# A change to a kernel

A Trainium2 kernel in raw Bass. Each change is traced through the code before it is run; then its result is given, and at the end why.

## The inputs

The reference program's inputs, by name, type and shape:

~~~text
x: float32 [32, 128, 128]
cond_1024: float32 [32, 128]
L0_cond_W_z: float32 [128, 128]
L0_cond_U_z: float32 [128, 128]
L0_cond_C_z: float32 [128, 128]
L0_cond_b_z: float32 [128]
L0_cond_W_r: float32 [128, 128]
L0_cond_U_r: float32 [128, 128]
L0_cond_C_r: float32 [128, 128]
L0_cond_b_r: float32 [128]
L0_cond_W: float32 [128, 128]
L0_cond_U: float32 [128, 128]
L0_cond_C: float32 [128, 128]
L0_cond_b: float32 [128]
L1_cond_router_w: float32 [8, 128]
L1_cond_router_t_w: float32 [8, 128]
L1_cond_router_bias: float32 [8]
L1_cond_sw1: float32 [256, 128]
L1_cond_sw3: float32 [256, 128]
L1_cond_sw2: float32 [128, 256]
L1_cond_rw1: float32 [8, 64, 128]
L1_cond_rw2: float32 [8, 128, 64]
L2_cond_base_up: float32 [128, 128]
L2_cond_base_down: float32 [128, 128]
L2_cond_ln_gamma: float32 [128]
L2_cond_ln_beta: float32 [128]
L2_cond_W1: float32 [128, 128]
L2_cond_bias1: float32 [128]
L2_cond_W2: float32 [128, 4096]
L2_cond_bias2: float32 [4096]
L3_cond_Wx: float32 [128, 128]
L3_cond_Wh: float32 [128, 128]
L3_cond_b: float32 [128]
~~~

## The kernel

This version passes the check below. Parts that the changes do not touch are left out, as marked.

~~~python
import concourse.bass as bass
from concourse import mybir
from contextlib import ExitStack
B, T, D = 32, 128, 128
NE, HR, HS = 8, 64, 256
R = 8
ST = 8
NC = T // ST
CB = ST * B
GB = 16
ROUTER_EPS = 1e-9
LN_EPS = 1e-5
EULER = 2.718281828459045
V_R, V_Z, V_H, V_T, V_B, V_END = 0, 128, 256, 384, 392, 520
# ... lines 15 to 20 left out
M_END = M_RB + 16
A_DOWN, A_UP, A_W1, A_GAMMA, A_BETA, A_BIAS1, A_BIAS2, A_WX, A_WH = 0, 128, 256, 384, 385, 386, 387, 419, 547
A_END = A_WH + 128
K_ID, K_HOT, K_MASK, K_LT = 0, 128, 128 + CB, 128 + CB + GB
K_END = K_LT + NE * NE
A1, B1, A2, B2 = range(4)
def recurrent_stack_kernel(nc, x_t, gru_pack, add_rows, cond_nat, moe_pack, ada_pack, w2_pack, const_pack, out_t):
# ... lines 28 to 30 left out
    with ctx:
# ... lines 32 to 35 left out
        def sem(name):
            return ctx.enter_context(nc.semaphore(name))
# ... lines 38 to 40 left out
        moe = sb("moe", [128, M_END])
        ada = sb("ada", [128, A_END])
# ... lines 43 to 45 left out
        hot = sb("hot", [96, CB], bf16)
        vparts = sb("vparts", [96, V_END], bf16)
# ... lines 48 to 52 left out
        x0_hi, x0_lo = sb("x0_hi", [128, CB], f32r), sb("x0_lo", [128, CB], f32r)
        filler = sb("filler", [128, 256], bf16)
        adapt = sb("adapt", [128, 4, B, R])
        adapt_t = sb("adapt_t", [128, 2, 2, 128])
# ... lines 57 to 59 left out
        neglog, expneg = sb("neglog", [128, 2 * NE]), sb("expneg", [128, 2, 2 * NE])
# ... lines 61 to 65 left out
        x0 = [sb(f"x0_{p}", [128, CB]) for p in range(2)]
        x1 = sb("x1", [128, CB])
        x2 = [sb(f"x2_{p}", [128, CB]) for p in range(2)]
        rnn = [sb(f"rnn{p}", [128, CB]) for p in range(2)]
        yout = [sb(f"yout{p}", [128, CB]) for p in range(2)]
        rgate, zgate, cand = sb("rgate", [128, B]), sb("zgate", [128, B]), sb("cand", [128, B])
        rh, keep, take = sb("rh", [128, B]), sb("keep", [128, B]), sb("take", [128, B])
        shared = sb("shared", [128, 2, CB])
        hid = sb("hid", [128, 4, CB])
# ... lines 75 to 80 left out
        proj = sb("proj", [128, 2, ST, GB])
        mid = sb("mid", [128, CB])
        ps_rh = [bank(f"ps_rh{p}") for p in range(2)]
        ps_z = [bank(f"ps_z{p}") for p in range(2)]
        ps_n = bank("ps_n")
        ps_a, ps_b, ps_c = bank("ps_a"), bank("ps_b"), bank("ps_c")
        s_cond_w, s_gru, s_rows, s_cond, s_moe, s_ada, s_const, s_h30 = (
# ... lines 88 to 91 left out
        y_stored = [sem(f"y_stored{p}") for p in range(2)]
# ... lines 93 to 105 left out
        n_mm, n_ready = sem("rnn_mm"), sem("rnn_ready")
        x_hi_ready, x_lo_ready, x0_hi_ready, x0_lo_ready = (sem(n) for n in ("x_high", "x_low", "x0_high", "x0_low"))
        x0_ready, router_mm, neg_ready, exp_ready, sum_ready, gate_chain, gates_ready = (sem(n) for n in (
            "x0_ready", "router_mm", "neg_logits_ready", "exp_ready", "exp_plus_one_ready", "gates_chain",
            "gates_ready"))
        sw1_mm, sw3_mm, sig_ready, sa_ready, shared_ready = (sem(n) for n in (
            "sw1_mm", "sw3_mm", "sigmoid_ready", "silu_ready", "shared_hidden_ready"))
        even_ready = sem("even_gates_ready")
        wide_ready = sem("gates_wide_half")
        rw1_mm, gelu_ready, gate_tp, hid_ready = (sem(n) for n in (
            "rw1_mm_half", "gelu_half", "gates_transposed_half", "hidden_half"))
        moe_mm, x1_ready = sem("moe_out_mm"), sem("x1_ready")
        u_mm, um_ready, pre_mm, mid_ready = (sem(n) for n in (
# ... lines 119 to 124 stand in the diff
            return slice(s * B, (s + n) * B)
        score, biased, rank = sel[:, 0], sel[:, 1], sel[:, 2]
        by_e = biased.unsqueeze(3).broadcast_to([128, 2, NE, NE])
        by_j = biased.unsqueeze(2).broadcast_to([128, 2, NE, NE])
        above, at_least, beats = pair[:, 0], pair[:, 1], pair[:, 2]
        chosen, picked, scaled_gates, even_gates = (gmask[:, n] for n in range(4))
# ... lines 131 to 139 stand in the diff
        GATE_STEPS, OTHER = 17, 13
        RNN_EARLY = 3
        def RNN_STEP(c, s):
            return c * ST + (s + RNN_EARLY - 3 * ST)
        def run_iterations(iteration, eng):
            for c in range(FIRST_LOOP):
                iteration(c // 2, c % 2)
# ... lines 147 to 154 stand in the diff
        def of_parity(h, p, lag):
            return h + (p - lag) // 2 + 1
        block = ctx.enter_context(nc.Block())
        @block.sync
        def _(sp):
            sp.dma_start(gru[:, 0:G_W], gru_pack[:, 0:G_W]).then_inc(s_cond_w, 16)
            sp.dma_start(xin[0][:, :], x_t[:, 0:CB]).then_inc(x_loaded[0], 16)
            sp.dma_start(gru[:, G_W:G_END], gru_pack[:, G_W:G_END]).then_inc(s_gru, 16)
            sp.dma_start(xin[1][:, :], x_t[:, CB:2 * CB]).then_inc(x_loaded[1], 16)
            sp.dma_start(rnn[1][:, cols(ST - 1)], gru_pack[:, 0:B]).then_inc(s_h30, 16)
            sp.dma_start(ada[:, :], ada_pack).then_inc(s_ada, 16)
            for m in range(4):
                sp.dma_start(w2[:, m], w2_pack[:, m]).then_inc(s_w2[m], 16)
            sp.dma_start(moe[:, :], moe_pack).then_inc(s_moe, 16)
            def iteration(h, p):
                c = 2 * h + p
                if has(c, -1) and not (isinstance(c, int) and c == 0):
                    sp.wait_ge(x0_ready, c)
                    sp.dma_start(xin[1 - p][:, :], x_t[:, bass.ds(c * CB + CB, CB)]).then_inc(x_loaded[1 - p], 16)
                if has(c, 3):
# ... lines 175 to 182 stand in the diff
                pool.wait_ge(x_hi_ready, k + 1)
                pool.tensor_tensor(x_lo[:, :], xin[p][:, :], x_hi[:, :].bitcast(f32),
                                   ALU.subtract).then_inc(x_lo_ready, 1)
            pool.memset(filler[:, :], 0.0).then_inc(s_fill, 1)
            pool.memset(hist[1][:, cols(ST - 1)], 0.0).then_inc(h_zero, 1)
# ... lines 188 to 195 left out
            pool.tensor_scalar(u_scaled[:, 0:2 * D], gru[:, G_U:G_U + 2 * D], 0.5, None, ALU.mult).then_inc(u_ready, 1)
# ... lines 197 to 201 left out
            def iteration(h, p):
                c = 2 * h + p
                if has(c, 1):
                    pool.wait_ge(neg_ready, c)
                    pool.tensor_tensor(expneg[:, 0, :], euler[:, :], neglog[:, :], ALU.pow).then_inc(exp_ready, 1)
                    pool.wait_ge(exp_ready, c)
                    pool.tensor_tensor(expneg[:, 1, :], expneg[:, 0, :], ones_wide[:, :], ALU.add).then_inc(sum_ready, 1)
                if has(c, 0) and has(c, -1):
                    low_x(c + 1, 1 - p)
                if has(c, 1):
                    pool.wait_ge(gate_chain, (c - 1) * (GATE_STEPS - 1) + OTHER + 1)
                    pool.tensor_tensor(even_gates, chosen, wide(other), ALU.mult).then_inc(even_ready, 1)
                if has(c, 3):
                    pool.wait_ge(x2_ready, c - 2)
                    pool.wait_ge(n_ready, c * ST - 2 * ST)
                    need(pool, y_stored[1 - p], 16 * of_parity(h, p, 5))
# ... lines 218 to 229 stand in the diff
            mm(ps_b[0:96, 0:V_B], gru[:, G_COND:G_COND + 96], gru[:, G_C:G_C + V_B], start=True,
               stop=True).then_inc(v_mm, 1)
            keep_warm(WARM_SPLIT // 2)
            pe.wait_ge(ln_dve, LN_OUT)
            pe.wait_ge(s_const, 16)
            nc.tensor.transpose(ps_c[:, 0:B], lnbuf[:, 3, :], ident[0:B, 0:B]).then_inc(ln_tp, 1)
            keep_warm(WARM_SPLIT // 2)
            def high_product(out, w, s_hi, first):
                mm(out, w, s_hi, start=first, stop=False, skip_group_check=True)
            def high_products(out, w_hi, w_lo, s_hi, first):
# ... lines 240 to 272 left out
            def adapter_mm(part_rank):
# ... lines 274 to 281 left out
                last = mm(bank_m[:, r * B:(r + 1) * B], w2[:, m, r, :], adah[:, 3, :], start=True, stop=True)
                if r == R - 1:
                    last.then_inc(w_mm, 1)
            def setup(c, s, slot):
# ... lines 286 to 290 left out
                if c == 0:
                    first = sum(ADAPTER_MM[:2 * s + slot])
                    for part_rank in range(first, first + ADAPTER_MM[2 * s + slot]):
                        adapter_mm(part_rank)
                if (c, s, slot) == (1, 1, 0):
                    pe.wait_ge(w_out, 4)
                    for k, m in enumerate((A1, B2)):
                        for g in range(2):
                            last = nc.tensor.transpose(ps_a[:, (2 * k + g) * 128:(2 * k + g + 1) * 128],
                                                       adapt[:, m, g * GB:(g + 1) * GB, :], ident)
                    last.then_inc(t_mm, 1)
            def group(t, g):
                return t.rearrange("p (t b) -> p t b", b=B)[:, :, g * GB:(g + 1) * GB]
            def down_product(c):
                pe.wait_ge(x1_ready, c - 1)
                mm(ps_a[:, 0:CB], ada[:, A_DOWN:A_DOWN + D], x1[:, :], start=True, stop=False, skip_group_check=True)
            def low_rank(part, src, done):
                for g in range(2):
                    last = mm(ps_a[:, CB + g * 128:CB + (g + 1) * 128], adapt[:, part, g * GB:(g + 1) * GB, :],
                              group(src[:, :], g), start=False, stop=True, skip_group_check=True)
                last.then_inc(done, 1)
            def u_product():
                low_rank(A2, x1, u_mm)
            def v_product():
                low_rank(B1, mid, v_product_mm)
            def add_low_rank(c, masked, k, done):
                pe.wait_ge(masked, c - 1)
                for g in range(2):
                    last = mm(group(ps_a[:, 0:CB], g), adapt_t[:, k, g, :], proj[:, g], start=False, stop=True,
                              skip_group_check=True)
                last.then_inc(done, 1)
            def up_product_of_mid(c):
                pe.wait_ge(mid_ready, c - 1)
                mm(ps_a[:, 0:CB], ada[:, A_UP:A_UP + D], mid[:, :], start=True, stop=False, skip_group_check=True)
            def router(c, p):
                pe.wait_ge(x0_ready, c)
                if isinstance(c, int) and c == 1:
                    pe.wait_ge(s_moe, 16)
                    pe.wait_ge(v_ready, 4)
                for k in range(2):
                    tile = slice(k * 128, (k + 1) * 128)
                    mm(ps_b[:, k * NE:(k + 1) * NE], x0[1 - p][:, tile], moe[:, M_RT:M_RT + NE],
                       start=True, stop=False)
                    last = mm(ps_b[:, k * NE:(k + 1) * NE], hot[:, tile], vparts[:, V_T:V_T + NE],
                              start=False, stop=True)
                last.then_inc(router_mm, 1)
            def up_high(out, part, k):
                w = slice(k * 128, (k + 1) * 128)
                high_products(out[:, part * CB:(part + 1) * CB], up_hi[:, w], up_lo[:, w], x0_hi[:, :], part == 0)
            def up_low(out, part, k):
                return low_product(out[:, part * CB:(part + 1) * CB], up_hi[:, k * 128:(k + 1) * 128], x0_lo[:, :])
            def gates_by_row(half):
                out, wide = (ps_c, ps_b)[half], gates_wide[half]
                for k in range(2):
                    for tile in range(2):
                        last = nc.tensor.transpose(
# ... lines 347 to 365 stand in the diff
                        v_product()
                if has(c, 1):
                    if s == 0:
                        router(c, p)
                    if s == 1:
                        pe.wait_ge(x0_lo_ready, c)
                        up_low(ps_c, 0, 0)
                    if s == 2:
                        up_low(ps_b, 0, 2)
                        up_high(ps_b, 1, 3)
                        up_low(ps_b, 1, 3).then_inc(sw3_mm, 1)
                    if s == 3:
                        pe.wait_ge(sa_ready, c)
                        up_high(ps_c, 0, 4)
                    if s == 4:
# ... lines 381 to 384 left out
                        up_low(ps_b, 1, 7).then_inc(rw1_mm, 1)
                    if s == 5:
                        need(pe, x2_ready, c - 1)
                        moe_down(0, 0)
                        moe_down(0, 1)
                    if s == 6:
                        pe.wait_ge(wide_ready, 2 * c - 1)
                        pe.wait_ge(gelu_ready, 2 * c - 1)
                        gates_by_row(0)
                    if s == 7:
                        pe.wait_ge(hid_ready, 2 * c - 1)
# ... lines 396 to 417 stand in the diff
                if s != ST - RNN_EARLY:
                    second_recurrence(c, p, s)
                if has(c, 1):
                    if s == 0:
                        if isinstance(c, int) and c == 1:
                            pe.wait_ge(up_lo_ready, 2)
                        pe.wait_ge(x0_hi_ready, c)
                        up_high(ps_c, 0, 0)
                        up_high(ps_c, 1, 1)
                    if s == 1:
                        up_low(ps_c, 1, 1).then_inc(sw1_mm, 1)
                        pe.wait_ge(neg_ready, c)
# ... lines 430 to 475 left out
            def iteration(h, p):
                c = 2 * h + p
                for s in range(ST):
                    before = hist[p][:, cols(s - 1)] if s else hist[1 - p][:, cols(ST - 1)]
                    if has(c, 0):
                        if isinstance(c, int) and c * ST + s == 0:
                            pe.wait_ge(h_zero, 1)
                            pe.wait_ge(u_ready, 2)
                        need(pe, h_ready, c * ST + s)
                        mm(ps_rh[p][:, cols(s)], gate_u(0), before, start=False, stop=True,
                           skip_group_check=True).then_inc(r_mm, 1)
                        mm(ps_z[p][:, cols(s)], gate_u(1), before, start=False, stop=True,
                           skip_group_check=True).then_inc(z_mm, 1)
                    slot_a(h, p, c, s)
                    if has(c, 0):
                        pe.wait_ge(rh_ready, c * ST + s + 1)
                        mm(ps_rh[p][:, CB + s * B:CB + (s + 1) * B], gate_u(2), rh[:, :], start=False, stop=True,
# ... lines 493 to 498 stand in the diff
            act.dma_start(rows[:, :], add_rows).then_inc(s_rows, 16)
            act.dma_start(const[:, :], const_pack).then_inc(s_const, 16)
            fn = nc.scalar.activation
            act.wait_ge(s_fill, 1)
            fn(table_load[:, :], filler[0:1, 0:1], ACT.Gelu)
            act.wait_ge(x_loaded[0], 16)
            fn(x_hi[:, :], xin[0][:, :], ACT.Copy).then_inc(x_hi_ready, 1)
            act.wait_ge(s_const, 16)
            fn(hot[:, :], const[0:96, K_HOT:K_HOT + CB], ACT.Copy).then_inc(s_hot, 1)
            act.wait_ge(s_gru, 16)
# ... lines 509 to 518 stand in the diff
                if isinstance(c, int) and c == 0 and s in (4, 5):
                    if s == 4:
                        act.wait_ge(s_moe, 16)
                    part = slice((s - 4) * 512, (s - 3) * 512)
                    fn(up_hi[:, part], moe[:, part], ACT.Copy).then_inc(up_hi_ready, 1)
                if isinstance(c, int) and (c, s) == (0, 1):
# ... lines 525 to 532 stand in the diff
                act.wait_ge(gates_ready, c)
                fn(gates_wide[half][:, :, :, :], gates[:, :, 4 * half:4 * half + 4].unsqueeze(3).broadcast_to(
                    [128, 2, NE // 2, HR]), ACT.Copy).then_inc(wide_ready, 1)
# ... lines 536 to 554 stand in the diff
                    if has(c, 0):
                        act.wait_ge(r_mm, c * ST + s + 1)
                        fn(rgate[:, :], ps_rh[p][:, cols(s)], ACT.Tanh, scale=0.5).then_inc(r_ready, 1)
                        act.wait_ge(z_mm, c * ST + s + 1)
                        fn(zgate[:, :], ps_z[p][:, cols(s)], ACT.Tanh, scale=0.5).then_inc(z_ready, 1)
                    slot_a(c, p, s)
                    if has(c, 0):
                        act.wait_ge(c_mm, c * ST + s + 1)
                        fn(cand[:, :], ps_rh[p][:, CB + s * B:CB + (s + 1) * B], ACT.Tanh).then_inc(cand_ready, 1)
                    if s == ST - RNN_EARLY:
                        slot_b(h, c, p, s)
                    if has(c, 3 if s < ST - RNN_EARLY else 2):
                        k = (s + RNN_EARLY) % ST
# ... lines 568 to 578 stand in the diff
            links = [0]
            def link(ins):
                links[0] += 1
                ins.then_inc(setup_chain, 1)
                dve.wait_ge(setup_chain, links[0])
# ... lines 584 to 618 left out
            def setup(c, s, slot):
                if c == 0 and s in (0, 1) and slot:
                    split_terms(slice(V_T, V_END), ((0, 1), (2,))[s])
                if c == 0 and s in (5, 6) and slot:
                    part = slice((s - 5) * 512, (s - 4) * 512)
# ... lines 624 to 636 left out
            def masked(c, done, out_sem):
                dve.wait_ge(done, c - 1)
                v.tensor_tensor(proj[:, :, :, :].rearrange("p g t b -> p (g t) b"),
                                ps_a[:, CB:2 * CB].rearrange("p (n b) -> p n b", b=GB),
                                mask.unsqueeze(1).broadcast_to([128, 2 * ST, GB]), ALU.mult).then_inc(out_sem, 1)
            def gate_steps(c, steps):
                done = (c - 1) * (GATE_STEPS - 1)
                def after(n):
                    dve.wait_ge(gate_chain, done + n + 1)
                for n in steps:
# ... lines 647 to 690 left out
                    if n == 15:
                        after(14)
                        ins = v.tensor_tensor(scaled_gates, picked, wide(scale), ALU.mult)
                    if n == 16:
                        after(15)
                        dve.wait_ge(even_ready, c)
                        v.tensor_tensor(gates[:, :, :], scaled_gates, even_gates, ALU.add).then_inc(gates_ready, 1)
                    else:
                        ins.then_inc(gate_chain, 1)
            def flat(t):
                return t.rearrange("p k n -> p (k n)")
            def gate_half(c, half):
# ... lines 703 to 727 stand in the diff
                        gate_steps(c, range(12, GATE_STEPS))
# ... lines 729 to 737 stand in the diff
                if has(c, 2):
# ... lines 739 to 757 stand in the diff
                    if s == 4:
                        gate_steps(c, range(9, 12))
                    if s == 6:
                        gate_half(c, 1)
                if s == ST - 1 and has(c, 0):
                    dve.wait_ge(h_ready, c * ST + ST)
                    v.scalar_tensor_tensor(x0[p][:, :], hist[p][:, :], 0.5, xin[p][:, :], ALU.mult,
                                           ALU.add).then_inc(x0_ready, 1)
            def iteration(h, p):
                c = 2 * h + p
                for s in range(ST):
                    g = c * ST + s
                    before = hist[p][:, cols(s - 1)] if s else hist[1 - p][:, cols(ST - 1)]
                    if has(c, 0):
                        dve.wait_ge(r_ready, g + 1)
                        v.scalar_tensor_tensor(rh[:, :], rgate[:, :], 1.0, before, ALU.add,
                                               ALU.mult).then_inc(rh_ready, 1)
                        dve.wait_ge(z_ready, g + 1)
                        v.scalar_tensor_tensor(keep[:, :], zgate[:, :], 1.0, before, ALU.subtract,
                                               ALU.mult).then_inc(keep_ready, 1)
                    slot_a(c, p, s)
                    if has(c, 0):
                        dve.wait_ge(keep_ready, g + 1)
                        dve.wait_ge(cand_ready, g + 1)
                        v.scalar_tensor_tensor(take[:, :], zgate[:, :], 1.0, cand[:, :], ALU.add,
                                               ALU.mult).then_inc(take_ready, 1)
                        dve.wait_ge(take_ready, g + 1)
                        v.scalar_tensor_tensor(hist[p][:, cols(s)], keep[:, :], -0.5, take[:, :], ALU.mult,
# ... lines 786 to 791 stand in the diff
    import concourse.bacc as bacc
    from concourse import mybir as mb
    from concourse.bass_utils import run_bass_kernel_spmd
    a = {k: np.asarray(v) for k, v in inputs.items()}
    n = lambda layer, name: a[f"L{layer}_cond_{name}"]
    f32 = np.float32
    x_t = a["x"].transpose(2, 1, 0).reshape(D, T * B)
    cond_t = a["cond_1024"].T
    gru_pack = np.concatenate(
        [cond_t] * 3 + [n(0, "C_r"), n(0, "C_z"), n(0, "C"), n(1, "router_t_w").T,
# ... lines 802 to 814 left out
    hot = np.zeros((128, CB), f32)
    for part in range(3):
        hot[part * B:(part + 1) * B] = np.tile(np.eye(B, dtype=f32), (1, ST))
    mask = np.repeat(np.eye(GB, dtype=f32), R, axis=0)
# ... lines 819 to 832 left out
~~~

## The check

Each version is built for the chip and then run in the instruction-level simulator with its race detector on. The run must end, and the outputs must be finite and agree with the reference within bounds. A version can fail by a data race, a semaphore race, a deadlock, NaN or inf, wrong values, a read of memory that it has not written, or a refusal by the build. The simulator fills memory that was never written with NaN and refuses most reads of bytes that still belong to an earlier tile.

## Change 1, to the kernel above

~~~diff
--- before.py
+++ after.py
@@ -119,6 +119,9 @@
             "u_mm", "u_masked", "mid_pre_mm", "mid_ready"))
         v_product_mm, vm_ready, ada_mm, x2_ready, y_ready = (sem(n) for n in (
             "v_mm_done", "v_masked", "adapter_out_mm", "x2_ready", "y_ready"))
+        moe_half, x1_half, u_mm_half, um_half, pre_half, mid_half, v_mm_half, vm_half, ada_half, x2_half, y_last = (
+            sem(n) for n in ("moe_out_half", "x1_half", "u_mm_half", "u_masked_half", "mid_pre_half", "mid_half",
+                             "v_mm_half", "v_masked_half", "adapter_out_half", "x2_half", "y_last_step"))
         mask = const[:, K_MASK:K_MASK + GB]
         lt = const[:, K_LT:K_LT + NE * NE].rearrange("p (e j) -> p e j", e=NE)
         def cols(s, n=1):
@@ -131,9 +134,13 @@
         den, den_eps, rden, ok, scale, other = (gst[:, n] for n in range(6))
         def wide(a):
             return a.unsqueeze(2).broadcast_to([128, 2, NE])
+        MOE_BANKS, RNN_BANKS = (ps_a, ps_z[1]), (ps_n, ps_a)
         def has(c, lag):
             return not isinstance(c, int) or 0 <= c - lag < NC
         FIRST_LOOP, LAST_LOOP = 5, 14
+        LAST = NC - 1
+        HALF = (slice(0, CB // 2), slice(CB // 2, CB))
+        HG = CB // 4
         ADAPTER_MM = (0, 0, 0, 0, 2, 3, 2, 2, 2, 3, 2, 4, 2, 4, 2, 4)
         EVACUATE = ((0, 4, 0), (0, 6, 0), (0, 7, 0), (1, 0, 0))
         WARM_START, WARM_SPLIT, WARM = 16, 22, ((4, 5), (0, 3), (1, 2))
@@ -147,8 +154,7 @@
             with eng.Fori(0, (LAST_LOOP + 1 - FIRST_LOOP) // 2) as i:
                 iteration(i + FIRST_LOOP // 2, 1)
                 iteration(i + (FIRST_LOOP + 1) // 2, 0)
-            for c in range(LAST_LOOP + 1, NC + 3):
-                iteration(c // 2, c % 2)
+            iteration(LAST // 2, LAST % 2)
         def need(eng, semaphore, count):
             if not isinstance(count, int) or count > 0:
                 eng.wait_ge(semaphore, count)
@@ -175,8 +181,14 @@
                     sp.wait_ge(y_ready, c - 2)
                     sp.dma_start(out_t[:, bass.ds((c - 3) * CB, CB)], yout[1 - p][:, :]).then_inc(y_stored[1 - p], 16)
             run_iterations(iteration, sp)
-            for p in range(2):
-                sp.wait_ge(y_stored[p], 16 * (NC // 2))
+            iteration(NC // 2, 0)
+            iteration(NC // 2, 1)
+            for count_of, steps in ((y_ready, slice(0, CB - B)), (y_last, slice(CB - B, CB))):
+                sp.wait_ge(count_of, NC if count_of is y_ready else 1)
+                sp.dma_start(out_t[:, LAST * CB + steps.start:LAST * CB + steps.stop],
+                             yout[1][:, steps]).then_inc(y_stored[1], 16)
+            sp.wait_ge(y_stored[0], 16 * (NC // 2))
+            sp.wait_ge(y_stored[1], 16 * (NC // 2 + 1))
         @block.gpsimd
         def _(pool):
             def low_x(k, p):
@@ -218,12 +230,19 @@
                     pool.tensor_tensor(yout[1 - p][:, :], x2[1 - p][:, :], rnn[1 - p][:, :],
                                        ALU.add).then_inc(y_ready, 1)
             run_iterations(iteration, pool)
+            iteration(NC // 2, 0)
+            iteration(NC // 2, 1)
+            pool.wait_ge(x2_half, 2)
+            pool.wait_ge(n_ready, T - 1)
+            pool.wait_ge(y_stored[1], 16 * (NC // 2 - 1))
+            pool.tensor_tensor(yout[1][:, 0:CB - B], x2[1][:, 0:CB - B], rnn[1][:, 0:CB - B],
+                               ALU.add).then_inc(y_ready, 1)
         @block.tensor
         def _(pe):
             mm = nc.tensor.matmul
-            def keep_warm(n):
+            def keep_warm(n, bank_of_zeros=ps_n):
                 for _ in range(n):
-                    mm(ps_n[:, 0:256], filler[:, 0:128], filler[:, :], start=True, stop=True)
+                    mm(bank_of_zeros[:, 0:256], filler[:, 0:128], filler[:, :], start=True, stop=True)
             pe.wait_ge(s_fill, 1)
             keep_warm(WARM_START)
             pe.wait_ge(s_cond_w, 16)
@@ -347,19 +366,18 @@
                             out[:, k * CB + tile * 128:k * CB + (tile + 1) * 128],
                             wide[:, tile, 2 * k:2 * k + 2, :], ident)
                 last.then_inc(gate_tp, 1)
-            def moe_down(k, half):
+            def moe_down(k, half, banks=(ps_a, ps_a)):
                 col, src = (M_SW2 + k * 128, shared[:, k]) if k < 2 else (M_RW2 + (k - 2) * 128, hid[:, k - 2])
                 part = slice(half * 128, (half + 1) * 128)
-                last = mm(ps_a[:, part], moe[:, col:col + 128], src[:, part], start=(k == 0 and half == 0),
+                first = k == 0 and (half == 0 or banks[0] is not banks[1])
+                return mm(banks[half][:, part], moe[:, col:col + 128], src[:, part], start=first,
                           stop=(k == 5), skip_group_check=True)
-                if (k, half) == (5, 1):
-                    last.then_inc(moe_mm, 1)
             def slot_a(h, p, c, s):
                 if isinstance(c, int):
                     setup(c, s, 0)
                 if has(c, 2):
                     if s == 0:
-                        moe_down(5, 1)
+                        moe_down(5, 1).then_inc(moe_mm, 1)
                     if s == 1:
                         u_product()
                     if s == 3:
@@ -396,22 +414,27 @@
                         moe_down(2, 0)
                         moe_down(2, 1)
                         moe_down(3, 0)
+            def rnn_step(q, k, step, out=ps_n):
+                before = rnn[q][:, cols(k - 1)] if k else rnn[1 - q][:, cols(ST - 1)]
+                need(pe, n_ready, step)
+                if isinstance(step, int) and step == 0:
+                    pe.wait_ge(s_h30, 16)
+                mm(out[:, cols(k)], ada[:, A_WH:A_WH + D], before, start=False, stop=True,
+                   skip_group_check=True).then_inc(n_mm, 1)
+            def rnn_input(q, part, out=ps_n):
+                mm(out[:, part], vparts[:, V_B:V_END], hot[:, part], start=True, stop=False,
+                   skip_group_check=True)
+                mm(out[:, part], ada[:, A_WX:A_WX + D], x2[q][:, part], start=False, stop=True,
+                   skip_group_check=True)
             def second_recurrence(c, p, s):
                 if s == ST - RNN_EARLY and has(c, 2):
                     pe.wait_ge(x2_ready, c - 1)
                     need(pe, n_ready, c * ST - 2 * ST)
-                    mm(ps_n[:, 0:CB], vparts[:, V_B:V_END], hot[:, :], start=True, stop=False, skip_group_check=True)
-                    mm(ps_n[:, 0:CB], ada[:, A_WX:A_WX + D], x2[p][:, :], start=False, stop=True,
-                       skip_group_check=True)
+                    rnn_input(p, slice(0, CB))
                 if has(c, 3 if s < ST - RNN_EARLY else 2):
                     k = (s + RNN_EARLY) % ST
                     q = p if s >= ST - RNN_EARLY else 1 - p
-                    before = rnn[q][:, cols(k - 1)] if k else rnn[1 - q][:, cols(ST - 1)]
-                    need(pe, n_ready, RNN_STEP(c, s))
-                    if isinstance(c, int) and RNN_STEP(c, s) == 0:
-                        pe.wait_ge(s_h30, 16)
-                    mm(ps_n[:, cols(k)], ada[:, A_WH:A_WH + D], before, start=False, stop=True,
-                       skip_group_check=True).then_inc(n_mm, 1)
+                    rnn_step(q, k, RNN_STEP(c, s))
             def slot_b(h, p, c, s):
                 if isinstance(c, int):
                     setup(c, s, 1)
@@ -493,6 +516,108 @@
                            skip_group_check=True).then_inc(c_mm, 1)
                     slot_b(h, p, c, s)
             run_iterations(iteration, pe)
+            def step(chunk, k):
+                out = RNN_BANKS[k * 2 // ST] if chunk == LAST else ps_n
+                rnn_step(chunk % 2, k, chunk * ST + k, out)
+            c = NC
+            moe_down(5, 1).then_inc(moe_mm, 1)
+            router(c, 0)
+            step(LAST - 2, 3)
+            pe.wait_ge(x0_hi_ready, c)
+            up_high(ps_c, 0, 0)
+            up_high(ps_c, 1, 1)
+            down_product(c)
+            u_product()
+            pe.wait_ge(x0_lo_ready, c)
+            up_low(ps_c, 0, 0)
+            up_low(ps_c, 1, 1).then_inc(sw1_mm, 1)
+            pe.wait_ge(neg_ready, c)
+            up_high(ps_b, 0, 2)
+            up_high(ps_b, 1, 3)
+            up_low(ps_b, 0, 2)
+            up_low(ps_b, 1, 3).then_inc(sw3_mm, 1)
+            step(LAST - 2, 4)
+            add_low_rank(c, um_ready, 1, pre_mm)
+            step(LAST - 2, 5)
+            up_product_of_mid(c)
+            v_product()
+            step(LAST - 2, 6)
+            for half, read_out in enumerate((sa_ready, shared_ready)):
+                pe.wait_ge(read_out, c)
+                out, k = (ps_c, ps_b)[half], 4 + 2 * half
+                up_high(out, 0, k)
+                up_high(out, 1, k + 1)
+                up_low(out, 0, k)
+                up_low(out, 1, k + 1).then_inc(rw1_mm, 1)
+                if half == 0:
+                    step(LAST - 2, 7)
+            add_low_rank(c, vm_ready, 0, ada_mm)
+            pe.wait_ge(x2_ready, c - 1)
+            pe.wait_ge(n_ready, LAST * ST - ST)
+            rnn_input(0, slice(0, CB))
+            step(LAST - 1, 0)
+            for k in range(2):
+                for half in range(2):
+                    moe_down(k, half, MOE_BANKS)
+            for half in range(2):
+                pe.wait_ge(wide_ready, 2 * c - 1 + half)
+                pe.wait_ge(gelu_ready, 2 * c - 1 + half)
+                gates_by_row(half)
+            step(LAST - 1, 1)
+            pe.wait_ge(hid_ready, 2 * c - 1)
+            for half in range(2):
+                moe_down(2, half, MOE_BANKS)
+                moe_down(3, half, MOE_BANKS)
+            step(LAST - 1, 2)
+            pe.wait_ge(hid_ready, 2 * c)
+            moe_down(4, 0, MOE_BANKS)
+            moe_down(4, 1, MOE_BANKS)
+            pe.wait_ge(hid_ready, 2 * c + 1)
+            moe_down(5, 0, MOE_BANKS).then_inc(moe_half, 1)
+            moe_down(5, 1, MOE_BANKS).then_inc(moe_half, 1)
+            def low_rank_half(h, part, src, ready, done):
+                pe.wait_ge(ready, h + 1)
+                for g in range(2):
+                    last = mm((ps_b, ps_c)[h][:, g * HG:(g + 1) * HG], adapt[:, part, g * GB:(g + 1) * GB, :],
+                              group(src[:, HALF[h]], g), start=(g == 0), stop=True, skip_group_check=True)
+                last.then_inc(done, 1)
+            def add_half(h, base, k, masked_half, done):
+                pe.wait_ge(masked_half, h + 1)
+                for g in range(2):
+                    last = mm(group(base[h][:, 0:CB // 2], g), adapt_t[:, k, g, :],
+                              proj[:, g, h * ST // 2:(h + 1) * ST // 2], start=False, stop=True,
+                              skip_group_check=True)
+                last.then_inc(done, 1)
+            def u_half(h):
+                low_rank_half(h, A2, x1, x1_half, u_mm_half)
+                mm(ps_rh[h][:, 0:CB // 2], ada[:, A_DOWN:A_DOWN + D], x1[:, HALF[h]], start=True, stop=False,
+                   skip_group_check=True)
+            def v_half(h):
+                low_rank_half(h, B1, mid, mid_half, v_mm_half)
+                mm(ps_z[h][:, 0:CB // 2], ada[:, A_UP:A_UP + D], mid[:, HALF[h]], start=True, stop=False,
+                   skip_group_check=True)
+            u_half(0)
+            step(LAST - 1, 3)
+            u_half(1)
+            add_half(0, ps_rh, 1, um_half, pre_half)
+            step(LAST - 1, 4)
+            add_half(1, ps_rh, 1, um_half, pre_half)
+            v_half(0)
+            step(LAST - 1, 5)
+            v_half(1)
+            add_half(0, ps_z, 0, vm_half, ada_half)
+            step(LAST - 1, 6)
+            add_half(1, ps_z, 0, vm_half, ada_half)
+            step(LAST - 1, 7)
+            pe.wait_ge(n_ready, LAST * ST)
+            pe.wait_ge(x2_half, 1)
+            rnn_input(1, HALF[0])
+            step(LAST, 0)
+            pe.wait_ge(x2_half, 2)
+            rnn_input(1, HALF[1], RNN_BANKS[1])
+            for k in range(1, ST):
+                step(LAST, k)
+                keep_warm(1, ps_rh[0])
         @block.scalar
         def _(act):
             act.dma_start(cond[:, :], cond_nat).then_inc(s_cond, 16)
@@ -509,10 +634,23 @@
             fn(gate_hi[:, :], gru[:, G_W:G_U], ACT.Copy).then_inc(gate_hi_ready, 1)
             act.wait_ge(v_mid_ready, 1)
             fn(vparts[32:64, 0:V_T], vtop[32:64, 0:V_T], ACT.Copy).then_inc(v_ready, 1)
+            def high_x0(c, p):
+                act.wait_ge(x0_ready, c)
+                fn(x0_hi[:, :], x0[1 - p][:, :], ACT.Copy).then_inc(x0_hi_ready, 1)
+            def gelu_mid(c):
+                act.wait_ge(pre_mm, c - 1)
+                fn(mid[:, :], ps_a[:, 0:CB], ACT.Gelu).then_inc(mid_ready, 1)
+            def tanh_w1(c):
+                act.wait_ge(sw1_mm, c)
+                fn(shared[:, :, :], ps_c[:, :].rearrange("p (k n) -> p k n", k=2),
+                   ACT.Tanh, scale=0.5).then_inc(sig_ready, 1)
+            def gelu_hidden(c, half):
+                act.wait_ge(rw1_mm, 2 * c - 1 + half)
+                fn(hid[:, 2 * half:2 * half + 2, :], (ps_c, ps_b)[half][:, :].rearrange(
+                    "p (k n) -> p k n", k=2), ACT.Gelu).then_inc(gelu_ready, 1)
             def slot_a(c, p, s):
                 if s == 0 and has(c, 1):
-                    act.wait_ge(x0_ready, c)
-                    fn(x0_hi[:, :], x0[1 - p][:, :], ACT.Copy).then_inc(x0_hi_ready, 1)
+                    high_x0(c, p)
                 if isinstance(c, int) and (c, s) == (0, 2):
                     act.wait_ge(v_mid_ready, 2)
                     fn(vparts[32:64, V_T:], vtop[32:64, V_T:], ACT.Copy).then_inc(v_ready, 1)
@@ -525,8 +663,7 @@
                     act.wait_ge(h2_mm, 1)
                     fn(adah[:, 3, :], ps_c[:, 0:B], ACT.Gelu, bias=ada[:, A_BIAS1:A_BIAS1 + 1]).then_inc(h2_ready, 1)
                 if s == 2 and has(c, 2):
-                    act.wait_ge(pre_mm, c - 1)
-                    fn(mid[:, :], ps_a[:, 0:CB], ACT.Gelu).then_inc(mid_ready, 1)
+                    gelu_mid(c)
                 if s == 6 and has(c, 1):
                     widen(c, 1)
             def widen(c, half):
@@ -536,19 +673,17 @@
             def slot_b(h, c, p, s):
                 if has(c, 1):
                     if s == 1:
-                        act.wait_ge(sw1_mm, c)
-                        fn(shared[:, :, :], ps_c[:, :].rearrange("p (k n) -> p k n", k=2),
-                           ACT.Tanh, scale=0.5).then_inc(sig_ready, 1)
+                        tanh_w1(c)
                     if s in (3, 4):
-                        half = s - 3
-                        act.wait_ge(rw1_mm, 2 * c - 1 + half)
-                        fn(hid[:, 2 * half:2 * half + 2, :], (ps_c, ps_b)[half][:, :].rearrange(
-                            "p (k n) -> p k n", k=2), ACT.Gelu).then_inc(gelu_ready, 1)
+                        gelu_hidden(c, s - 3)
                     if s == 5:
                         widen(c, 0)
                 if s == 1 and has(c, 0) and has(c, -1):
                     act.wait_ge(x_loaded[1 - p], 16 * of_parity(h, p, -1))
                     fn(x_hi[:, :], xin[1 - p][:, :], ACT.Copy).then_inc(x_hi_ready, 1)
+            def rnn_tanh(q, k, step, src=ps_n):
+                act.wait_ge(n_mm, step + 1)
+                fn(rnn[q][:, cols(k)], src[:, cols(k)], ACT.Tanh).then_inc(n_ready, 1)
             def iteration(h, p):
                 c = 2 * h + p
                 for s in range(ST):
@@ -568,11 +703,40 @@
                         q = p if s >= ST - RNN_EARLY else 1 - p
                         if k == 0:
                             need(act, y_ready, c - 3)
-                        act.wait_ge(n_mm, RNN_STEP(c, s) + 1)
-                        fn(rnn[q][:, cols(k)], ps_n[:, cols(k)], ACT.Tanh).then_inc(n_ready, 1)
+                        rnn_tanh(q, k, RNN_STEP(c, s))
                     if s != ST - RNN_EARLY:
                         slot_b(h, c, p, s)
             run_iterations(iteration, act)
+            def step(chunk, k):
+                rnn_tanh(chunk % 2, k, chunk * ST + k, RNN_BANKS[k * 2 // ST] if chunk == LAST else ps_n)
+            def gelu_mid_half(h):
+                act.wait_ge(pre_half, h + 1)
+                fn(mid[:, HALF[h]], ps_rh[h][:, 0:CB // 2], ACT.Gelu).then_inc(mid_half, 1)
+            c = NC
+            high_x0(c, 0)
+            step(LAST - 2, 3)
+            tanh_w1(c)
+            step(LAST - 2, 4)
+            gelu_mid(c)
+            step(LAST - 2, 5)
+            step(LAST - 2, 6)
+            gelu_hidden(c, 0)
+            step(LAST - 2, 7)
+            gelu_hidden(c, 1)
+            step(LAST - 1, 0)
+            widen(c, 0)
+            widen(c, 1)
+            step(LAST - 1, 1)
+            step(LAST - 1, 2)
+            step(LAST - 1, 3)
+            gelu_mid_half(0)
+            step(LAST - 1, 4)
+            gelu_mid_half(1)
+            for k in range(5, ST):
+                step(LAST - 1, k)
+            act.wait_ge(y_ready, NC - 2)
+            for k in range(ST):
+                step(LAST, k)
         @block.vector
         def _(dve):
             v = nc.vector
@@ -703,25 +867,46 @@
                 dve.wait_ge(gate_tp, 2 * c - 1 + half)
                 part = flat(hid[:, 2 * half:2 * half + 2, :])
                 v.tensor_tensor(part, part, (ps_c, ps_b)[half][:, :], ALU.mult).then_inc(hid_ready, 1)
+            def negate_logits(c):
+                dve.wait_ge(router_mm, c)
+                v.tensor_scalar(neglog[:, :], ps_b[:, 0:2 * NE], -1.0, None, ALU.mult).then_inc(neg_ready, 1)
+            def low_x0(c, p):
+                dve.wait_ge(x0_hi_ready, c)
+                v.tensor_tensor(x0_lo[:, :], x0[1 - p][:, :], x0_hi[:, :].bitcast(f32),
+                                ALU.subtract).then_inc(x0_lo_ready, 1)
+            def silu_w1(c):
+                dve.wait_ge(sig_ready, c)
+                v.scalar_tensor_tensor(flat(shared[:, :, :]), flat(shared[:, :, :]), 1.0, ps_c[:, :],
+                                       ALU.add, ALU.mult).then_inc(sa_ready, 1)
+            def times_w3(c):
+                dve.wait_ge(sw3_mm, c)
+                dve.wait_ge(sa_ready, c)
+                v.tensor_tensor(flat(shared[:, :, :]), flat(shared[:, :, :]), ps_b[:, :],
+                                ALU.mult).then_inc(shared_ready, 1)
+            def make_x1(part, p, src, done, count, ready):
+                dve.wait_ge(done, count)
+                v.scalar_tensor_tensor(x1[:, part], src[:, part], 1.0 / 6.0, x0[p][:, part], ALU.mult,
+                                       ALU.add).then_inc(ready, 1)
+            def make_x2(c, p):
+                dve.wait_ge(ada_mm, c - 1)
+                need(dve, y_ready, c - 3)
+                v.scalar_tensor_tensor(x2[p][:, :], x1[:, :], 2.0, ps_a[:, 0:CB], ALU.mult,
+                                       ALU.add).then_inc(x2_ready, 1)
             def slot_a(c, p, s):
                 if isinstance(c, int):
                     setup(c, s, 0)
                 if has(c, 2):
                     if s == 0:
-                        dve.wait_ge(moe_mm, c - 1)
-                        v.scalar_tensor_tensor(x1[:, :], ps_a[:, 0:CB], 1.0 / 6.0, x0[p][:, :], ALU.mult,
-                                               ALU.add).then_inc(x1_ready, 1)
+                        make_x1(slice(0, CB), p, ps_a, moe_mm, c - 1, x1_ready)
+                    if s == 1:
+                        masked(c, u_mm, um_ready)
                 if has(c, 1):
                     if s == 0:
-                        dve.wait_ge(router_mm, c)
-                        v.tensor_scalar(neglog[:, :], ps_b[:, 0:2 * NE], -1.0, None, ALU.mult).then_inc(neg_ready, 1)
+                        negate_logits(c)
                     if s == 2:
                         gate_steps(c, range(0, 3))
                     if s == 3:
-                        dve.wait_ge(sw3_mm, c)
-                        dve.wait_ge(sa_ready, c)
-                        v.tensor_tensor(flat(shared[:, :, :]), flat(shared[:, :, :]), ps_b[:, :],
-                                        ALU.mult).then_inc(shared_ready, 1)
+                        times_w3(c)
                     if s == 4:
                         gate_steps(c, range(6, 9))
                     if s == 5:
@@ -729,9 +914,6 @@
                     if s == 6:
                         dve.wait_ge(gelu_ready, 2 * c - 1)
                         gate_half(c, 0)
-                if has(c, 2):
-                    if s == 1:
-                        masked(c, u_mm, um_ready)
             def slot_b(c, p, s):
                 if isinstance(c, int):
                     setup(c, s, 1)
@@ -739,19 +921,12 @@
                     if s == 3:
                         masked(c, v_product_mm, vm_ready)
                     if s == 4:
-                        dve.wait_ge(ada_mm, c - 1)
-                        need(dve, y_ready, c - 3)
-                        v.scalar_tensor_tensor(x2[p][:, :], x1[:, :], 2.0, ps_a[:, 0:CB], ALU.mult,
-                                               ALU.add).then_inc(x2_ready, 1)
+                        make_x2(c, p)
                 if has(c, 1):
                     if s == 0:
-                        dve.wait_ge(x0_hi_ready, c)
-                        v.tensor_tensor(x0_lo[:, :], x0[1 - p][:, :], x0_hi[:, :].bitcast(f32),
-                                        ALU.subtract).then_inc(x0_lo_ready, 1)
+                        low_x0(c, p)
                     if s == 2:
-                        dve.wait_ge(sig_ready, c)
-                        v.scalar_tensor_tensor(flat(shared[:, :, :]), flat(shared[:, :, :]), 1.0, ps_c[:, :],
-                                               ALU.add, ALU.mult).then_inc(sa_ready, 1)
+                        silu_w1(c)
                         gate_steps(c, range(3, 4))
                     if s == 3:
                         gate_steps(c, range(4, 6))
@@ -786,6 +961,45 @@
                                                ALU.add).then_inc(h_ready, 1)
                     slot_b(c, p, s)
             run_iterations(iteration, dve)
+            c = NC
+            make_x1(slice(0, CB), 0, ps_a, moe_mm, c - 1, x1_ready)
+            negate_logits(c)
+            low_x0(c, 0)
+            masked(c, u_mm, um_ready)
+            silu_w1(c)
+            times_w3(c)
+            gate_steps(c, range(0, 4))
+            masked(c, v_product_mm, vm_ready)
+            gate_steps(c, range(4, 10))
+            make_x2(c, 0)
+            gate_steps(c, range(10, GATE_STEPS))
+            gate_half(c, 0)
+            dve.wait_ge(gate_tp, 2 * c)
+            for k in range(2):
+                v.tensor_tensor(hid[:, 2 + k, :], hid[:, 2 + k, :], ps_b[:, k * CB:(k + 1) * CB],
+                                ALU.mult).then_inc(hid_ready, 1)
+            for h in range(2):
+                make_x1(HALF[h], 1, MOE_BANKS[h], moe_half, h + 1, x1_half)
+            def masked_half(h, done, ready):
+                dve.wait_ge(done, h + 1)
+                v.tensor_tensor(proj[:, :, h * ST // 2:(h + 1) * ST // 2, :],
+                                (ps_b, ps_c)[h][:, 0:2 * HG].rearrange("p (g t b) -> p g t b", g=2, b=GB),
+                                mask.unsqueeze(1).unsqueeze(1).broadcast_to([128, 2, ST // 2, GB]),
+                                ALU.mult).then_inc(ready, 1)
+            for h in range(2):
+                masked_half(h, u_mm_half, um_half)
+            for h in range(2):
+                masked_half(h, v_mm_half, vm_half)
+            for h in range(2):
+                dve.wait_ge(ada_half, h + 1)
+                dve.wait_ge(y_ready, NC - 2)
+                v.scalar_tensor_tensor(x2[1][:, HALF[h]], x1[:, HALF[h]], 2.0, ps_z[h][:, 0:CB // 2], ALU.mult,
+                                       ALU.add).then_inc(x2_half, 1)
+            dve.wait_ge(y_stored[1], 16 * (NC // 2 - 1))
+            dve.wait_ge(n_ready, T)
+            dve.wait_ge(x2_half, 2)
+            v.tensor_tensor(yout[1][:, CB - B:CB], x2[1][:, CB - B:CB], rnn[1][:, CB - B:CB],
+                            ALU.add).then_inc(y_last, 1)
 _INPUTS = ["x_t", "gru_pack", "add_rows", "cond_nat", "moe_pack", "ada_pack", "w2_pack", "const_pack"]
 def kernel(**inputs):
     import numpy as np
~~~

### Trace

1. Hunks in order.
- Eleven semaphores are added, from `moe_half` to `y_last`.
- `MOE_BANKS`, `RNN_BANKS`, `LAST`=15, `HALF` and `HG`=64 are added.
- `run_iterations` now ends at c=15 instead of c=18.
- SP and Pool call iterations 16 and 17 by hand. SP stores chunk 15 in two DMAs, and Pool adds columns 0:224 of it.
- `keep_warm` takes a bank. `moe_down` takes banks and returns its instruction. The RNN helpers are factored out.
- PE, ACT and DVE get straight-line tails.
- DVE's `masked(c, u_mm, um_ready)` moves within `slot_a`.

2. Refactored steady state. With default banks, `first = k == 0 and (half == 0 or ...)` reduces to the old expression. `moe_down(5, 1).then_inc(moe_mm, 1)` keeps one increment per chunk in the printed calls. DVE's moved `masked` is at s=1, where the printed `has(c, 1)` cases of `slot_a` hold nothing, so its order is unchanged. `rnn_step` and `rnn_tanh` receive the same `RNN_STEP` numbers.

3. Handover at c=16. Iteration 15 ended with RNN chunk 13, k=2, because s=7 gives k=(7+3)%8=2. The tail starts with `step(LAST - 2, 3)`, index 107, and `RNN_STEP(16,0)` is 128+3-24=107. The counts agree. `moe_mm` becomes 15, and `make_x1` waits c-1=15.

4. Could the tail deadlock in its first part?
- PE: router (`x0_ready` 16), step 107, `x0_hi_ready` 16, down (`x1_ready` 15), u, `x0_lo_ready`, sw1, `neg_ready`, sw3, step 108, `um_ready` 15.
- DVE: x1, neglog, x0_lo, masked, silu, times_w3. Each needs only an earlier PE, ACT or DVE item.
- ACT: high_x0, step 107, tanh_w1, step 108, gelu_mid. `gelu_mid` waits `pre_mm` 15, which PE issues after step 108.
- PE then needs `mid_ready` 15, and ACT's step 109 follows `gelu_mid`, so PE's next n_ready counts arrive. No cycle is found.

5. Banks in that part.
- ps_a: `down_product` starts after `x1_ready`, the add after `um_ready`, `up_product_of_mid` after `mid_ready`, and the second add after `vm_ready`. Each wait covers the last reader.
- ps_c: its next group follows `sa_ready`, after both tanh and silu have read it.
- ps_b: the router's logits are read before `neg_ready`, and the w3 product before `shared_ready`.
- In `up_high`, part 0 starts and part 1 does not. The bank-wide clear precedes part 1, so part 1 overwrites correctly.

6. The gates. DVE runs steps 0..3, 4..9 and 10..16, so every number occurs once and in order. Pool waits 15*16+14=254 increments, which is steps 0..13. DVE's step 16 then waits `even_ready` 16. The bodies of steps 0..14 are left out. The tail omits DVE's `gelu_ready` wait before `gate_half(c, 0)`. Does that expose hid? PE issues `gates_by_row(0)` after `gelu_ready` 31, and DVE waits `gate_tp` 31, so ACT's write is already complete. Likewise `gate_tp` 32 implies `gelu_ready` 32.

7. `hid_ready` goes to 31 from `gate_half`, then 32 and 33 from the two per-k products. PE waits 31 before hid 0 and 1, 32 before hid 2, and 33 before hid 3, which matches `(k - 2)`.

8. MoE of chunk 15 in two banks. Both k=0 calls have start=True, one on ps_a[:,0:128] and one on ps_z[1][:,128:256]. ps_a was last read by `make_x2`, and PE has waited `x2_ready` 15. ps_z[1] was last read by ACT for GRU step 127, and that precedes `x0_ready` 16. DVE reads ps_a at `moe_half` 1 while PE may write ps_z[1]: the banks differ.

9. Missing y wait in ACT's tail: `step(LAST - 1, 0)` overwrites rnn[0], which Pool reads for chunk 12 (y_ready 13), and the old `need(act, y_ready, c - 3)` is absent. Is it unordered? DVE's `make_x2(16, 0)` needs y_ready 13 before `x2_ready` 15. PE waits `x2_ready` 15 before the step's matmul, and ACT waits `n_mm` 113. That chain orders it. For chunk 15, ACT waits y_ready 14 explicitly.

10. Half-chunk adapter shapes. `group(x1[:,HALF[h]], g)` is [128,4,16], 64 columns, and fits `g * HG`. g=0 starts the bank and g=1 overwrites cleared bits. `masked_half` views 128 columns as 2x4x16, and proj's half and the mask have the same shape. The pattern has three free dimensions, and it reads one PSUM operand. The page on DVE operands mentions `s3s3d3_tt` as three 3-D patterns; the free dimensions here number three, as in `by_e` and `by_j`.

11. Half-chunk hazards.
- ps_b is rewritten by `low_rank_half(0, ...)` only after `x1_half` 1, and DVE issued that after both ps_b products. ps_c follows `x1_half` 2.
- `v_half(0)` reuses ps_b after `mid_half` 1, which follows `pre_half` 1 and `um_half` 1. ps_c has the same chain with 2.
- The proj half h is rewritten after `v_mm_half` h+1, and PE's earlier read preceded `pre_half` h+1.
- ps_rh[0] and ps_z[0] last served chunk 14. ps_z[1] is restarted by `v_half(1)` after `x1_half` 2, so DVE has read the MoE half.
- x1 is read again by DVE for x2 after `ada_half`, which follows PE's `x1_half` wait, so the same-engine dependency has a semaphore chain.

12. ACT and PE order in the halves. ACT runs step 115, gelu half 0, step 116, gelu half 1, step 117. PE runs u0, step 115, u1, add0, step 116, add1, v0 (`mid_half` 1), step 117 (n_ready 117), v1 (`mid_half` 2). `pre_half` 2 comes before any wait for `mid_half`, so this completes.

13. Last RNN chunk. PE waits n_ready 120 and `x2_half` 1 and starts ps_n[:,0:128]. After `x2_half` 2 it starts ps_a[:,128:256]. Index `k * 2 // ST` is 0 for k=0..3 and 1 for k=4..7, on both PE and ACT. ps_a's reader, `make_x1` half 0, is long finished. `keep_warm(1, ps_rh[0])` writes a bank whose gelu reader finished before `mid_half` 1.

14. Output.
- Pool's final add waits n_ready 127, covering seven steps, 224 columns. DVE waits 128 for the last 32. Their yout[1] columns are disjoint.
- y_stored[1] at 112 counts the seven stores of chunks 1..13. The eighth DMA needs y_ready 16, which Pool raises after its own 112 wait, so its partial increments cannot help either wait reach 112.
- SP finally waits 144 for all nine, and 128 for the eight of parity 0.
- x2[1] is overwritten after y_ready 14, when Pool has read chunk 13.

15. Weighing: no printed line leaves a read, bank or count open. The riskiest new access is the rnn[0] write without a direct y wait, closed through `need(dve, y_ready, c - 3)` and `pe.wait_ge(x2_ready, c - 1)`. Next is the reuse of ps_z[1], closed by `x1_half` 2. Omitted gate-step bodies leave slight doubt. The forecast is that the version passes.

Verdict before the run: it passes the check (chance of passing: 88 in 100).

### Result

The version passed the check.

## Why change 1 passed

A near version failed with a data race:

~~~text
RaceCondition: Single-core race (core 0)
WRITE(yout1) without proper synchronization with prior op READ(yout1) that updates y_stored1 to 112, but this WRITE only waited on y_stored1 >= 96. The prior op is SDMA packets on HWDGE queue of SP (qSPDynamicHW) engines 0,1,2,3,4,5,6,7,8,9,10,11,12,13,14,15 (#38 on engine 0).
Prior Instruction I-131 :  SP DMACopy wait:S[y_ready]>=14 out=[dt.float32@out_dram_set+3328:[[4096, 128], [1, 256]]] in=[dt.float32@yout1_set:[[256, 128], [1, 256]]] queue=qSPDynamicHW mode=Copy oob_is_err=True cce_op=AluOpType.bypass single_packet=False ant_dge_precooked=True  update:S[y_stored1]+=16
[cut]
~~~

From that version to this one:

~~~diff
--- before.py
+++ after.py
@@ -996,4 +996,5 @@
                 v.scalar_tensor_tensor(x2[1][:, HALF[h]], x1[:, HALF[h]], 2.0, ps_z[h][:, 0:CB // 2], ALU.mult,
                                        ALU.add).then_inc(x2_half, 1)
+            dve.wait_ge(y_stored[1], 16 * (NC // 2 - 1))
             dve.wait_ge(n_ready, T)
             dve.wait_ge(x2_half, 2)
~~~

The easiest place to break is the reuse of `yout[1]` for the last 32 columns. Chunk 13's store reads that whole buffer, and the new tail has two writers: Pool for `0:CB - B` and DVE for `CB - B:CB`. Pool's wait on `y_stored[1]` protects only Pool's write, because DVE does not wait on the `y_ready` increment to 16 that follows it. Here DVE has its own `dve.wait_ge(y_stored[1], 16 * (NC // 2 - 1))`, which is 112: seven stores, chunks 1 to 13, at 16 each.

The near version lacks exactly that line. Its message names the store I-131, at `out_dram_set+3328` (13*256, chunk 13) with `y_ready>=14`, as the prior read. The WRITE had only `y_stored1 >= 96` behind it. That 96 likely comes through DVE's `y_ready` 14: Pool's add for chunk 13 first needed 16*6. The message does not print the writing instruction, but the one-line difference fixes it as DVE's last add.

The rule comes from the message and the DMA page: only the full increment shows that a DMA has finished. The count 112 cannot be met by mixed increments. The next DMA on that semaphore needs `y_ready` 16, which follows Pool's own 112 wait, and the last one needs `y_last`, which DVE raises later. Chip behaviour is not run.

The trace in hindsight. The forecast was right. Step 14 decided it: it counted seven stores to 112 and showed that later DMAs cannot help "either wait reach 112". It neither quoted DVE's wait nor said that Pool's wait leaves DVE's write uncovered, and step 15 ranked the `rnn[0]` and `ps_z[1]` reuse as riskiest instead. Step 11 closed ps_b by `x1_half` 1 and DVE's issue order; PE's `pe.wait_ge(hid_ready, 2 * c + 1)`, 33, closes it too. Steps 6 and 15 rested on the omitted gate-step bodies, and the pass settles that doubt for the simulator only.

To carry over. When a final buffer write is split between two engines, check that each writer itself has a wait, direct or through a semaphore chain, that covers the full completion count of the earlier DMA reading that buffer.
